# A change to a kernel

A Trainium2 kernel in Tile for eight cores. Each change is traced through the code before it is run; then its result is given, and at the end why.

## The inputs

From the reference program:

~~~python
kernel_name = 'mk_prb_d1_jaxref_r8_70d9e1'
~~~

The reference program's inputs, by name, type and shape, before any split over the cores:

~~~text
L0_attn_hidden_states: bfloat16 [1, 2048, 256]
L0_attn_Wq: bfloat16 [256, 256]
L0_attn_bq: bfloat16 [256]
L0_attn_Wk: bfloat16 [256, 256]
L0_attn_bk: bfloat16 [256]
L0_attn_Wv: bfloat16 [256, 256]
L0_attn_bv: bfloat16 [256]
L0_attn_Wo: bfloat16 [256, 256]
L0_attn_bo: bfloat16 [256]
L0_ffn_router_w: bfloat16 [8, 256]
L0_ffn_gate_w: bfloat16 [8, 176, 256]
L0_ffn_up_w: bfloat16 [8, 176, 256]
L0_ffn_down_w: bfloat16 [8, 256, 176]
~~~

## The kernel

This version passes the check below.

~~~python
import math
import numpy as np
import concourse.bass as bass
import concourse.tile as tile
from concourse import mybir
BF = mybir.dt.bfloat16
F32 = mybir.dt.float32
ACT = mybir.ActivationFunctionType
ALU = mybir.AluOpType
AX = mybir.AxisListType
N_CORES = 8
SEQ, HID, HEADS, HD = 2048, 256, 16, 16
E, I = 8, 176
IC = I // 2
START = math.ceil(0.1 * SEQ)
RECENT = math.ceil(0.25 * SEQ)
TOK = SEQ // N_CORES
SLOT0 = 2
SLOTS = [2, 3, 4, 5, 6, 7]
NKEY = {s: 128 for s in SLOTS}
NKEY[7] = START - 128
FRAC = 0.4375
SPAN = 304.0
GROUP = [list(range(N_CORES))]
EW = 2 * 2 * I + 2 * HID
CON = 128 + 128 + E + 2 + 4
def input_shard_spec():
    cores = ("core_a", "core_b", "hbm")
    return {
        "L0_ffn_gate_w": (cores, None, None),
        "L0_ffn_up_w": (cores, None, None),
        "L0_ffn_down_w": (cores, None, None),
    }
def _tables():
    import ml_dtypes
    theta = 1.0 / 10000.0 ** (np.arange(0, HD, 2, dtype=np.float32) / HD)
    d = np.arange(HD)
    sign = np.where(d % 2 == 0, 1.0, -1.0)
    tab = np.zeros((N_CORES, 128, 3, 2, HD), np.float32)
    p = np.arange(128)
    for r in range(N_CORES):
        for t, tok in enumerate((((r + 10) % 16) * 128 + p, r * TOK + 2 * p, r * TOK + 2 * p + 1)):
            ang = tok.astype(np.float32)[:, None] * theta[d // 2][None, :]
            tab[r, :, t, 0] = np.cos(ang)
            tab[r, :, t, 1] = np.sin(ang) * sign
    con = np.zeros((128, CON), np.float32)
    con[:, :128] = np.eye(128)
    for j in range(4):
        con[32 * j:32 * j + 16, 128 + 32 * j + 16] = -FRAC
        con[32 * j:32 * j + 16, 128 + 32 * j + 17] = -(1.0 - FRAC)
    con[:, 256:256 + E] = np.arange(E)
    row = np.arange(128) % 32
    con[:, 256 + E] = np.where(row == 17, SPAN, 0.0)
    con[:, 257 + E] = np.where(row == 17, 0.0, 3e38)
    return tab.astype(ml_dtypes.bfloat16), con.astype(ml_dtypes.bfloat16)
def kernel(tc: tile.TileContext, ins: dict, outs: list) -> None:
    nc = tc.nc
    x = ins["L0_attn_hidden_states"][0]
    out = outs[0][0]
    tab_np, con_np = _tables()
    tab_d = nc.inline_tensor(tab_np, name="rope")
    con_d = nc.inline_tensor(con_np, name="consts")
    def flat(ap):
        return ap.rearrange("p a b -> p (a b)")
    eng = mybir.EngineType
    with (
        tc.manual_schedule(engines={eng.PE, eng.Activation, eng.DVE, eng.Pool}),
        tc.sbuf_pool(name="big", bufs=1) as sb,
        tc.sbuf_pool(name="work", bufs=2) as wk,
        tc.sbuf_pool(name="pp", bufs=6) as pp,
        tc.psum_pool(name="ps", bufs=3) as ps,
        tc.psum_pool(name="po", bufs=1) as po,
        tc.psum_pool(name="pm", bufs=1) as pm,
    ):
        def spsum(shape, dt, nm):
            return ps.tile(shape, dt, tag="s", name=nm)
        def mpsum(shape, dt, nm):
            return pm.tile(shape, dt, tag="m", name=nm)
        nc.scalar.preload_act_table_set("natural_log_exp_and_others")
        con = sb.tile([128, CON], BF, name="con")
        xs = sb.tile([128, 3, HID], BF, name="xs")
        tab = sb.tile([128, 3, 2, HD], BF, name="tab")
        w_k = sb.tile([128, 2, HID], BF, name="w_k")
        w_q = sb.tile([128, 2, HID], BF, name="w_q")
        w_v = sb.tile([128, 2, HID], BF, name="w_v")
        w_o = sb.tile([128, 2, HID], BF, name="w_o")
        brow = sb.tile([1, 4, HID], BF, name="brow")
        rw = sb.tile([E, HID], BF, name="rw")
        wg = sb.tile([IC, 2, HID], BF, name="wg")
        wu = sb.tile([IC, 2, HID], BF, name="wu")
        wd = sb.tile([128, 2, I], BF, name="wd")
        def wload(eng, dst, nm):
            eng.dma_start(out=dst[:], in_=ins[nm][:, :].rearrange("(t p) d -> p t d", p=128))
        def bload(eng, i, nm):
            eng.dma_start(out=brow[:, i, :], in_=ins[nm][None, :])
        pid = nc.sync.partition_id()
        nc.scalar.dma_start(out=con[:], in_=con_d[:, :])
        wload(nc.scalar, w_k, "L0_attn_Wk")
        kblk = (pid + 10) & 15
        nc.sync.dma_start(out=xs[:, 0, :], in_=x[bass.ds(kblk * 128, 128), :])
        nc.sync.dma_start(out=xs[:, 1:3, :], in_=x[bass.ds(pid * TOK, TOK), :].rearrange("(p t) d -> p t d", t=2))
        nc.sync.dma_start(out=tab[:], in_=tab_d[bass.ds(pid, 1), :, :, :, :].rearrange("o p a b c -> (o p) a b c"))
        wload(nc.scalar, w_q, "L0_attn_Wq")
        wload(nc.scalar, w_v, "L0_attn_Wv")
        bload(nc.gpsimd, 0, "L0_attn_bk")
        bload(nc.gpsimd, 1, "L0_attn_bq")
        bload(nc.gpsimd, 2, "L0_attn_bv")
        nc.sync.dma_start(out=wg[:], in_=ins["L0_ffn_gate_w"][0].rearrange("(c p) d -> p c d", p=IC))
        nc.sync.dma_start(out=wu[:], in_=ins["L0_ffn_up_w"][0].rearrange("(c p) d -> p c d", p=IC))
        nc.sync.dma_start(out=wd[:], in_=ins["L0_ffn_down_w"][0].rearrange("(c p) i -> p c i", p=128))
        nc.gpsimd.dma_start(out=rw[:], in_=ins["L0_ffn_router_w"][:, :])
        bload(nc.gpsimd, 3, "L0_attn_bo")
        wload(nc.sync, w_o, "L0_attn_Wo")
        ident = con[:, 0:128]
        maskc = con[:, 128:256]
        eps = sb.tile([128, 1], F32, name="eps")
        nc.vector.memset(eps[:], 1e-5)
        ones = sb.tile([128, 128], BF, name="ones")
        nc.vector.memset(ones[:], 1.0)
        kpad = sb.tile([128, HEADS, 32], BF, name="kpad")
        nc.vector.memset(kpad[:], 0.0)
        nc.vector.memset(kpad[:, :, 16:18], 1.0)
        qpad = sb.tile([128, 2, HEADS, 32], BF, name="qpad")
        nc.vector.memset(qpad[:], 0.0)
        ew = sb.tile([128, EW], BF, name="ew")
        nc.vector.memset(ew[:, 4 * I:], 0.0)
        vx = sb.tile([128, HEADS, 32], BF, name="vx")
        nc.gpsimd.memset(vx[:], 1.0)
        wop = sb.tile([128, 2, HEADS, 32], BF, name="wop")
        scr = sb.tile([1, 8], BF, name="scr")
        st = sb.tile([128, 3, 6], F32, name="st")
        mv = sb.tile([128, 3, 2], F32, name="mv")
        lnv = sb.tile([128, 3], F32, name="lnv")
        rstd = sb.tile([128, 3], F32, name="rstd")
        xn = sb.tile([128, 3, HID], BF, name="xn")
        def stats(t):
            nc.vector.bn_stats(out=st[:, t, :], in_=xs[:, t, :])
        def aggr(t):
            nc.vector.bn_aggr(out=mv[:, t, :], in_=st[:, t, :])
        def rs(t0, t1):
            nc.scalar.activation(lnv[:, t0:t1], mv[:, t0:t1, 1], ACT.Ln, bias=eps[:])
            nc.scalar.activation(rstd[:, t0:t1], lnv[:, t0:t1], ACT.Exp, scale=-0.5)
        def norm(t):
            nc.vector.tensor_scalar(
                out=xn[:, t, :], in0=xs[:, t, :], scalar1=mv[:, t, 0:1], scalar2=rstd[:, t:t + 1],
                op0=ALU.subtract, op1=ALU.mult,
            )
        def wT(w, nm):
            p = spsum([128, 2, HID], BF, nm + "_ps")
            for hc in range(2):
                for et in range(2):
                    nc.tensor.transpose(p[:, hc, et * 128:(et + 1) * 128], w[:, et, hc * 128:(hc + 1) * 128], ident)
            t = sb.tile([128, 2, HID], BF, name=nm)
            nc.scalar.copy(t[:], p[:])
            return t
        def tok_T(srcs, nm):
            n = len(srcs)
            p = spsum([128, 2, n, 128], BF, nm + "_ps")
            for hc in range(2):
                for k, s in enumerate(srcs):
                    nc.tensor.transpose(p[:, hc, k, :], s[:, hc * 128:(hc + 1) * 128], ident)
            t = sb.tile([128, 2, n, 128], BF, name=nm)
            nc.scalar.copy(t[:], p[:])
            return t
        def project(dst, xt, t, w, b):
            nc.tensor.matmul(dst, lhsT=ones[0:1, :], rhs=brow[0:1, b, :], start=True, stop=False)
            for hc in range(2):
                nc.tensor.matmul(dst, lhsT=xt[:, hc, t, :], rhs=w[:, hc, :], start=False, stop=hc == 1)
        def rope_mul(src, n, t0, k):
            t = wk.tile([128, 2, HEADS, HD], BF, name=f"rope{k}")
            nc.vector.tensor_tensor(
                out=t[:, 0:n], in0=src.rearrange("p n (h d) -> p n h d", d=HD),
                in1=tab[:, t0:t0 + n, k, :][:, :, None, :].broadcast_to([128, n, HEADS, HD]), op=ALU.mult,
            )
            return t
        def rope_add(dst, tt, n):
            u, v, o = (z.rearrange("p n h (d two) -> p n h d two", two=2) for z in (tt[0][:, 0:n], tt[1][:, 0:n], dst))
            for b in range(2):
                nc.vector.tensor_add(o[:, :, :, :, b], u[:, :, :, :, b], v[:, :, :, :, 1 - b])
        wkT = wT(w_k, "wkT")
        stats(0)
        aggr(0)
        rs(0, 1)
        stats(1)
        stats(2)
        norm(0)
        xkT = tok_T([xn[:, 0, :]], "xkT")
        aggr(1)
        aggr(2)
        rs(1, 3)
        norm(1)
        norm(2)
        kps = spsum([128, 1, HID], F32, "kps")
        project(kps[:, 0, :], xkT, 0, wkT, 0)
        wqT = wT(w_q, "wqT")
        xqT = tok_T([xn[:, t, :] for t in (1, 2)], "xqT")
        rope_add(kpad[:, None, :, 0:HD], [rope_mul(kps[:], 1, 0, k) for k in range(2)], 1)
        ktp = spsum([128, 4, 128], BF, "ktp")
        for m in range(4):
            nc.tensor.transpose(ktp[:, m, :], kpad[:, 4 * m:4 * m + 4, :], ident)
        kown = sb.tile([128, 4, 128], BF, name="kown")
        nc.scalar.copy(kown[:, 0:2, :], ktp[:, 0:2, :])
        nc.scalar.copy(kown[:, 2:4, :], ktp[:, 2:4, :])
        qps = spsum([128, 2, HID], F32, "qps")
        for t in range(2):
            project(qps[:, t, :], xqT, t, wqT, 1)
        qr = [rope_mul(qps[:], 2, 1, 0)]
        sown = sb.tile([128, 8], BF, name="sown")
        nc.vector.tensor_reduce(out=sown[:, 0:4], in_=kown[:], axis=AX.X, op=ALU.max)
        nc.vector.tensor_reduce(out=sown[:, 4:8], in_=kown[:], axis=AX.X, op=ALU.min)
        wvT = wT(w_v, "wvT")
        vps = mpsum([128, 1, HID], F32, "vps")
        project(vps[:, 0, :], xkT, 0, wvT, 2)
        nc.scalar.copy(vx[:, :, 0:HD], vps[:, 0, :].rearrange("p (h d) -> p h d", d=HD))
        qr.append(rope_mul(qps[:], 2, 1, 1))
        rope_add(qpad[:, :, :, 0:HD], qr, 2)
        qT = spsum([128, 4, TOK], F32, "qT")
        for m in range(4):
            for t in range(2):
                nc.tensor.matmul(
                    qT[:, m, t * 128:(t + 1) * 128], lhsT=qpad[:, t, 4 * m:4 * m + 4, :], rhs=ident,
                    start=t == 0 and m % 2 == 0, stop=False, skip_group_check=True,
                )
        q0 = sb.tile([128, 4, TOK], BF, name="q0")
        qn = sb.tile([128, 4, TOK], BF, name="qn")
        for a, b in ((0, 2), (2, 0)):
            nc.vector.tensor_copy(q0[:, a:a + 2, :], qT[:, a:a + 2, :])
            nc.scalar.activation(qn[:, b:b + 2, :], qT[:, b:b + 2, :], ACT.Relu, scale=-1.0)
        gup = mpsum([128, 2, 2 * I], BF, "gup")
        for k, w in enumerate((wg, wu)):
            for ic in range(2):
                for hc in range(2):
                    nc.tensor.transpose(
                        gup[:, hc, k * I + ic * IC:k * I + (ic + 1) * IC],
                        w[:, ic, hc * 128:(hc + 1) * 128], con[0:IC, 0:IC],
                    )
        nc.scalar.copy(ew[:, 0:4 * I].rearrange("p (c f) -> p c f", c=2), gup[:])
        dnp = mpsum([IC, 2, HID], BF, "dnp")
        for hc in range(2):
            for ic in range(2):
                nc.tensor.transpose(dnp[:, ic, hc * 128:(hc + 1) * 128], wd[:, hc, ic * IC:(ic + 1) * IC], ident)
        nc.scalar.copy(ew[0:IC, 4 * I:EW].rearrange("p (c f) -> p c f", c=2), dnp[:])
        def gathered(shape, nm):
            return sb.tile([128, N_CORES] + shape, BF, name=nm)
        kall = [gathered([256], f"kall{i}") for i in range(2)]
        vall = [gathered([256], f"vall{i}") for i in range(2)]
        sall = gathered([8], "sall")
        ewa = gathered([4 * I], "ewa")
        ewd = gathered([2 * HID], "ewd")
        parts = [
            (kall[0], flat(kown[:, 0:2, :])), (sall, sown[:]), (vall[0], flat(vx[:, 0:8, :])),
            (kall[1], flat(kown[:, 2:4, :])), (vall[1], flat(vx[:, 8:16, :])),
            (ewa, ew[:, 0:4 * I]), (ewd, ew[:, 4 * I:]),
        ]
        with tc.collective(replica_groups=GROUP, shared_outs=[d[:] for d, _ in parts], sems=len(parts)) as cc:
            incs = [
                cc.remote_dma_broadcast_einops(dst[:], src, remote_sem=s, repeat="R p f -> S p R f")
                for (dst, src), s in zip(parts, cc.sems)
            ]
            for k, ((dst, _), s, inc) in enumerate(zip(parts, cc.sems, incs)):
                cc.wait_inc(s, inc, acquire=[dst[:]])
                nc.gpsimd.memset(scr[0:1, k:k + 1], 0.0)
                if k == 1:
                    nc.gpsimd.memset(wop[:], 0.0)
                    nc.gpsimd.tensor_copy(wop[:, :, :, 0:HD], w_o[:].rearrange("p c (h d) -> p c h d", d=HD))
        kst = sb.tile([128, 2, 4], F32, name="kst")
        nc.vector.tensor_reduce(
            out=kst[:, 0, :], in_=sall[:, SLOT0:, 0:4].rearrange("p r m -> p m r"), axis=AX.X, op=ALU.max)
        nc.vector.tensor_reduce(
            out=kst[:, 1, :], in_=sall[:, SLOT0:, 4:8].rearrange("p r m -> p m r"), axis=AX.X, op=ALU.min)
        nc.vector.tensor_sub(kst[:, 1, :], kst[:, 0, :], kst[:, 1, :])
        qa = [sb.tile([128, TOK], BF, name=f"qa{m}") for m in range(4)]
        def shift(m):
            kd = wk.tile([128, 2, 128], BF, name="kd")
            for k, src in enumerate((q0, qn)):
                nc.vector.tensor_scalar_mul(kd[:, k, :], maskc, kst[:, k, m:m + 1])
                nc.tensor.matmul(
                    qT[:, m, :], lhsT=kd[:, k, :], rhs=src[:, m, :], start=False, stop=k == 1, skip_group_check=True
                )
            nc.vector.tensor_scalar(
                out=qa[m][:], in0=qT[:, m, :], scalar1=con[:, 256 + E:257 + E], scalar2=con[:, 257 + E:258 + E],
                op0=ALU.add, op1=ALU.min,
            )
        otile = {}
        obuf = [sb.tile([128, TOK], BF, name=f"ob{m}") for m in range(4)]
        obT = [sb.tile([128, 8, 32], BF, name=f"obT{k}") for k in range(2)]
        for t in obT:
            nc.gpsimd.memset(t[:], 0.0)
        lmin = sb.tile([128, 4], F32, name="lmin")
        PAIRS = ((2, 3), (4, 5), (6, 7))
        def scores(m, pair):
            s = [spsum([128, 2, 2, TOK], F32, "sc") for _ in range(2)]
            for ci, c in enumerate(pair):
                for j in (2, 3, 0, 1):
                    nc.tensor.matmul(
                        s[j // 2][:, j % 2, ci, :],
                        lhsT=kall[m // 2][32 * j:32 * j + 32, c, (m % 2) * 128:(m % 2 + 1) * 128],
                        rhs=qa[m][32 * j:32 * j + 32, :], start=ci == 0, stop=ci == 1, tile_position=(32 * j, 0),
                        skip_group_check=True,
                    )
            return s
        def exps(s):
            p = []
            for k in range(2):
                t = pp.tile([128, 2, 2, TOK], BF, name="p")
                nc.scalar.activation(
                    t[:].rearrange("p a b c -> p (a b c)"), s[k][:].rearrange("p a b c -> p (a b c)"), ACT.Exp, scale=0.25
                )
                p.append(t)
            return p
        def pv(m, pair, p):
            if m not in otile:
                otile[m] = po.tile([128, TOK], F32, tag="o", name="o")
            o = otile[m]
            for ci, c in enumerate(pair):
                n = NKEY[c]
                for j in range(4):
                    h = 4 * (m % 2) + j
                    nc.tensor.matmul(
                        o[32 * j:32 * j + 32, :], lhsT=vall[m // 2][0:n, c, 32 * h:32 * h + 32],
                        rhs=p[j // 2][0:n, j % 2, ci, :],
                        start=c == SLOTS[0], stop=c == SLOTS[-1], tile_position=(0, 32 * j), skip_group_check=True,
                    )
        def finish_half(m):
            ot = wk.tile([128, 8, 32], F32, name="ot")
            nc.vector.transpose(ot[:].rearrange("p a b -> p (a b)"), otile[m][:])
            rl = wk.tile([128, 8], F32, name="rl")
            nc.vector.tensor_scalar_max(rl[:], ot[:, :, 16], 1e-35)
            nc.vector.tensor_reduce(out=lmin[:, m:m + 1], in_=rl[:], axis=AX.X, op=ALU.min)
            nc.vector.reciprocal(rl[:], rl[:])
            nc.vector.tensor_tensor(
                out=obT[m % 2][:, :, 0:HD], in0=ot[:, :, 0:HD], in1=rl[:, :, None].broadcast_to([128, 8, HD]), op=ALU.mult)
            nc.vector.transpose(obuf[m][:], flat(obT[m % 2][:]))
        fill = []
        def piece(cost):
            def add(fn):
                fill.append((cost, fn))
                return fn
            return add
        rT = sb.tile([128, 2, E], BF, name="rT")
        xrT = sb.tile([128, 2, 2, 128], BF, name="xrT")
        cs = sb.tile([128, E], F32, name="cs")
        lg = sb.tile([128, 2, E], F32, name="lg")
        top = sb.tile([128, 2, 8], F32, name="top")
        idx = sb.tile([128, 2, 8], mybir.dt.uint32, name="idx")
        idxf = sb.tile([128, 2], F32, name="idxf")
        oh = sb.tile([128, 2, E], BF, name="oh")
        dd = sb.tile([128, 2], F32, name="dd")
        wt = sb.tile([128, 2], F32, name="wt")
        ohT = sb.tile([8, 2, 128], BF, name="ohT")
        mask_d = nc.dram_tensor("mask_d", [E, TOK], BF)
        mk = sb.tile([128, E, TOK], BF, name="mk")
        woT = sb.tile([128, 4, HID], BF, name="woT")
        @piece(1)
        def _():
            rtp = mpsum([128, 2, E], BF, "rtp")
            for hc in range(2):
                nc.tensor.transpose(rtp[:, hc, :], rw[:, hc * 128:(hc + 1) * 128], con[0:E, 0:E])
            nc.vector.tensor_copy(rT[:], rtp[:])
        @piece(2)
        def _():
            xrp = mpsum([128, 2, 2, 128], BF, "xrp")
            for hc in range(2):
                for t in range(2):
                    nc.tensor.transpose(xrp[:, hc, t, :], xs[:, 1 + t, hc * 128:(hc + 1) * 128], ident)
            nc.vector.tensor_copy(xrT[:], xrp[:])
        @piece(2)
        def _():
            lgp = mpsum([128, 3, E], F32, "lgp")
            for t in range(2):
                for hc in range(2):
                    nc.tensor.matmul(lgp[:, t, :], lhsT=xrT[:, hc, t, :], rhs=rT[:, hc, :], start=hc == 0, stop=hc == 1)
            for hc in range(2):
                nc.tensor.matmul(lgp[:, 2, :], lhsT=ones[:], rhs=rT[:, hc, :], start=hc == 0, stop=hc == 1)
            nc.vector.tensor_scalar_mul(cs[:], lgp[:, 2, :], -1.0)
            for t in range(2):
                nc.vector.scalar_tensor_tensor(
                    out=lg[:, t, :], in0=cs[:], scalar=mv[:, 1 + t, 0:1], in1=lgp[:, t, :], op0=ALU.mult, op1=ALU.add
                )
            for t in range(2):
                nc.vector.max(out=top[:, t, :], in_=lg[:, t, :])
            for t in range(2):
                nc.vector.max_index(out=idx[:, t, :], in_max=top[:, t, :], in_values=lg[:, t, :])
            nc.vector.tensor_copy(idxf[:], idx[:, :, 0])
            for t in range(2):
                nc.vector.tensor_scalar(
                    out=oh[:, t, :], in0=con[:, 256:256 + E], scalar1=idxf[:, t:t + 1], scalar2=None, op0=ALU.is_equal
                )
            nc.vector.tensor_sub(dd[:], top[:, :, 1], top[:, :, 0])
            nc.vector.tensor_mul(dd[:], dd[:], rstd[:, 1:3])
        @piece(1)
        def _():
            ohp = mpsum([8, 2, 128], BF, "ohp")
            for t in range(2):
                nc.tensor.transpose(ohp[:, t, :], oh[:, t, :], ident)
            nc.vector.tensor_copy(ohT[:], ohp[:])
            nc.sync.dma_start(out=mask_d[:, :], in_=flat(ohT[:]))
            nc.sync.dma_start(out=mk[:], in_=mask_d[:, :][None, :, :].broadcast_to([128, E, TOK]))
        @piece(3)
        def _():
            wop_ps = mpsum([128, 4, HID], BF, "wop_ps")
            for m in range(4):
                for et in range(2):
                    nc.tensor.transpose(wop_ps[:, m, et * 128:(et + 1) * 128], wop[:, et, 4 * m:4 * m + 4, :], ident)
            nc.vector.tensor_copy(woT[:], wop_ps[:])
            nc.scalar.activation(wt[:], dd[:], ACT.Exp)
            nc.vector.tensor_scalar_add(wt[:], wt[:], 1.0)
            nc.vector.reciprocal(wt[:], wt[:])
        xm = [sb.tile([128, 2, TOK], BF, name=f"xm{e}") for e in range(E)]
        def mask_x(e):
            nc.vector.tensor_tensor(
                out=xm[e][:], in0=xqT[:].rearrange("p c t k -> p c (t k)"),
                in1=mk[:, e, :][:, None, :].broadcast_to([128, 2, TOK]), op=ALU.mult,
            )
        actT = sb.tile([128, 2, TOK], BF, name="actT")
        nc.gpsimd.memset(actT[:], 0.0)
        am = [sb.tile([128, 2, TOK], BF, name=f"am{e}") for e in range(E)]
        def mask_a(e):
            nc.vector.tensor_tensor(
                out=am[e][:], in0=actT[:], in1=mk[:, e, :][:, None, :].broadcast_to([128, 2, TOK]), op=ALU.mult)
        gu = {}
        gsb = [sb.tile([128, 2, I], F32, name=f"gsb{t}") for t in range(2)]
        sgs = [sb.tile([128, I], F32, name=f"sg{t}") for t in range(2)]
        def gate_up(t, e):
            if e == 0:
                gu[t] = mpsum([128, 2, I], F32, "gu")
            if t == 0:
                mask_x(e)
            for hc in range(2):
                nc.tensor.matmul(
                    flat(gu[t][:]), lhsT=xm[e][:, hc, t * 128:(t + 1) * 128],
                    rhs=ewa[:, e, hc * 2 * I:(hc + 1) * 2 * I],
                    start=e == 0 and hc == 0, stop=e == E - 1 and hc == 1,
                )
            if e == E - 1:
                nc.vector.tensor_copy(gsb[t][:], gu[t][:])
        def silu_exp(t):
            nc.scalar.activation(sgs[t][:], gsb[t][:, 0, :], ACT.Exp, scale=-1.0)
        def silu(t):
            sg = sgs[t]
            nc.vector.tensor_scalar_add(sg[:], sg[:], 1.0)
            nc.vector.reciprocal(sg[:], sg[:])
            nc.vector.scalar_tensor_tensor(
                out=gsb[t][:, 0, :], in0=gsb[t][:, 0, :], scalar=wt[:, t:t + 1], in1=sg[:], op0=ALU.mult, op1=ALU.mult)
            act = wk.tile([128, I], BF, name="act")
            nc.vector.tensor_mul(act[:], gsb[t][:, 1, :], gsb[t][:, 0, :])
            ap = mpsum([IC, 2, 128], BF, "actp")
            for ic in range(2):
                nc.tensor.transpose(ap[:, ic, :], act[:, ic * IC:(ic + 1) * IC], ident)
            nc.vector.tensor_copy(actT[0:IC, :, t * 128:(t + 1) * 128], ap[:])
        for t in range(2):
            for e in range(E):
                fill.append((2, lambda t=t, e=e: gate_up(t, e)))
        fill.append((0, None))
        fill.append((1, lambda: (silu_exp(0), silu_exp(1))))
        fill.append((0, None))
        fill.append((1, lambda: (silu(0), silu(1))))
        fill.append((0, None))
        ymoe = sb.tile([128, 2, HID], F32, name="ymoe")
        ytile = {}
        def down(e):
            if e == 0:
                ytile["y"] = mpsum([128, 2, HID], F32, "y")
            y = ytile["y"]
            mask_a(e)
            for t in range(2):
                for ic in range(2):
                    nc.tensor.matmul(
                        y[:, t, :], lhsT=am[e][:, ic, t * 128:(t + 1) * 128],
                        rhs=ewd[:, e, ic * HID:(ic + 1) * HID],
                        start=e == 0 and t == 0 and ic == 0, stop=False, skip_group_check=True,
                    )
            if e == E - 1:
                for t in range(2):
                    nc.tensor.matmul(
                        y[:, t, :], lhsT=ones[0:1, :], rhs=brow[0:1, 3, :], start=False, stop=True, skip_group_check=True)
                nc.vector.tensor_add(ymoe[:], y[:], xs[:, 1:3, :])
        for e in range(E):
            fill.append((4, lambda e=e: down(e)))
        def run_fill(budget):
            while fill and budget > 0:
                c, fn = fill.pop(0)
                if fn is None:
                    return
                fn()
                budget -= c
        units = [(m, pair) for m in range(4) for pair in PAIRS]
        shift(0)
        s = scores(*units[0])
        for m in range(1, 4):
            shift(m)
        for u, (m, pair) in enumerate(units):
            p = exps(s)
            run_fill(4 if u else 1)
            if u + 1 < len(units):
                s = scores(*units[u + 1])
            run_fill(3 if u else 0)
            pv(m, pair, p)
            if pair == PAIRS[-1]:
                finish_half(m)
        while fill:
            run_fill(100)
        z = mpsum([128, 2, HID], F32, "z")
        for m in range(4):
            for t in range(2):
                nc.tensor.matmul(
                    z[:, t, :], lhsT=obuf[m][:, t * 128:(t + 1) * 128], rhs=woT[:, m, :],
                    start=m == 0 and t == 0, stop=m == 3, skip_group_check=True,
                )
        res = sb.tile([128, 2, HID], BF, name="res")
        allr = [sb.tile([128, N_CORES, HID], BF, name=f"allr{t}") for t in range(2)]
        nc.vector.tensor_add(res[:, 0, :], z[:, 0, :], ymoe[:, 0, :])
        nc.vector.tensor_add(res[:, 1, :], z[:, 1, :], ymoe[:, 1, :])
        with tc.collective(replica_groups=GROUP, shared_outs=[a[:] for a in allr], sems=2) as cc:
            incs = [
                cc.remote_dma_broadcast_einops(allr[t][:], res[:, t, :], remote_sem=cc.sems[t], repeat="R p f -> S p R f")
                for t in range(2)
            ]
            for t in range(2):
                cc.wait_inc(cc.sems[t], incs[t], acquire=[allr[t][:]])
                nc.gpsimd.memset(scr[0:1, t:t + 1], 0.0)
        o4 = out.rearrange("(r p t) d -> p r t d", p=128, t=2)
        for t in range(2):
            nc.sync.dma_start(out=o4[:, :, t, :], in_=allr[t][:])
~~~

## The check

Each version is built for the chip and then run in the instruction-level simulator with its race detector on. The run must end, and the outputs must be finite and agree with the reference within bounds. A version can fail by a data race, a semaphore race, a deadlock, NaN or inf, wrong values, a read of memory that it has not written, or a refusal by the build. The simulator fills memory that was never written with NaN and refuses most reads of bytes that still belong to an earlier tile. Tile gives a tile its slot at its first write; tiles of one tag take their slots in the order in which the code first writes them, while other ready work may be reordered; a deadlock over slots is found when the kernel is built. The race detector takes semaphore waits and drains, with what follows from them, as order. Queue order serves between TensorE's matmuls and transposes, except in the row-tile case below; on another engine it does not order a compute instruction's write after an earlier compute instruction's read, whatever the distance. It also counts as data races, when nothing orders them, two engines on one PSUM bank and 32-partition quadrant, reads included; two matmuls from different row tiles of one tiling mode into one bank and quadrant; and two Pool instructions in which different Q7 cores both read or both write the same 16 partitions, the cores being counted from each operand's start partition. A wait on an engine's compute instruction covers its earlier compute instructions. Most reads of SBUF or PSUM bytes last written under another tensor's name are refused, padding included.

## Change 1, to the kernel above

~~~diff
--- before.py
+++ after.py
@@ -101,7 +101,7 @@
         nc.sync.dma_start(out=xs[:, 1:3, :], in_=x[bass.ds(pid * TOK, TOK), :].rearrange("(p t) d -> p t d", t=2))
         nc.sync.dma_start(out=tab[:], in_=tab_d[bass.ds(pid, 1), :, :, :, :].rearrange("o p a b c -> (o p) a b c"))
         wload(nc.scalar, w_q, "L0_attn_Wq")
-        wload(nc.scalar, w_v, "L0_attn_Wv")
+        wload(nc.gpsimd, w_v, "L0_attn_Wv")
         bload(nc.gpsimd, 0, "L0_attn_bk")
         bload(nc.gpsimd, 1, "L0_attn_bq")
         bload(nc.gpsimd, 2, "L0_attn_bv")
@@ -145,14 +145,12 @@
                 out=xn[:, t, :], in0=xs[:, t, :], scalar1=mv[:, t, 0:1], scalar2=rstd[:, t:t + 1],
                 op0=ALU.subtract, op1=ALU.mult,
             )
-        def wT(w, nm):
+        def wT_ps(w, nm):
             p = spsum([128, 2, HID], BF, nm + "_ps")
             for hc in range(2):
                 for et in range(2):
                     nc.tensor.transpose(p[:, hc, et * 128:(et + 1) * 128], w[:, et, hc * 128:(hc + 1) * 128], ident)
-            t = sb.tile([128, 2, HID], BF, name=nm)
-            nc.scalar.copy(t[:], p[:])
-            return t
+            return p
         def tok_T(srcs, nm):
             n = len(srcs)
             p = spsum([128, 2, n, 128], BF, nm + "_ps")
@@ -166,66 +164,38 @@
             nc.tensor.matmul(dst, lhsT=ones[0:1, :], rhs=brow[0:1, b, :], start=True, stop=False)
             for hc in range(2):
                 nc.tensor.matmul(dst, lhsT=xt[:, hc, t, :], rhs=w[:, hc, :], start=False, stop=hc == 1)
-        def rope_mul(src, n, t0, k):
-            t = wk.tile([128, 2, HEADS, HD], BF, name=f"rope{k}")
+        def rope_mul(src, t0, k, nm):
+            t = sb.tile([128, HEADS, HD], BF, name=nm)
             nc.vector.tensor_tensor(
-                out=t[:, 0:n], in0=src.rearrange("p n (h d) -> p n h d", d=HD),
-                in1=tab[:, t0:t0 + n, k, :][:, :, None, :].broadcast_to([128, n, HEADS, HD]), op=ALU.mult,
+                out=t[:], in0=src.rearrange("p (h d) -> p h d", d=HD),
+                in1=tab[:, t0, k, :][:, None, :].broadcast_to([128, HEADS, HD]), op=ALU.mult,
             )
             return t
-        def rope_add(dst, tt, n):
-            u, v, o = (z.rearrange("p n h (d two) -> p n h d two", two=2) for z in (tt[0][:, 0:n], tt[1][:, 0:n], dst))
+        def rope_add(dst, tt):
+            u, v, o = (z.rearrange("p h (d two) -> p h d two", two=2) for z in (tt[0][:], tt[1][:], dst))
             for b in range(2):
-                nc.vector.tensor_add(o[:, :, :, :, b], u[:, :, :, :, b], v[:, :, :, :, 1 - b])
-        wkT = wT(w_k, "wkT")
+                nc.vector.tensor_add(o[:, :, :, b], u[:, :, :, b], v[:, :, :, 1 - b])
+        wkT = sb.tile([128, 2, HID], BF, name="wkT")
+        wqT = sb.tile([128, 2, HID], BF, name="wqT")
+        wvT = sb.tile([128, 2, HID], BF, name="wvT")
+        rT = sb.tile([128, 2, E], BF, name="rT")
+        xrT = sb.tile([128, 2, 2, 128], BF, name="xrT")
+        wk_ps = wT_ps(w_k, "wk")
+        nc.scalar.copy(wkT[:], wk_ps[:])
+        wq_ps = wT_ps(w_q, "wq")
         stats(0)
         aggr(0)
         rs(0, 1)
         stats(1)
         stats(2)
-        norm(0)
-        xkT = tok_T([xn[:, 0, :]], "xkT")
         aggr(1)
         aggr(2)
         rs(1, 3)
+        norm(0)
+        nc.vector.tensor_copy(wqT[:], wq_ps[:])
         norm(1)
         norm(2)
-        kps = spsum([128, 1, HID], F32, "kps")
-        project(kps[:, 0, :], xkT, 0, wkT, 0)
-        wqT = wT(w_q, "wqT")
-        xqT = tok_T([xn[:, t, :] for t in (1, 2)], "xqT")
-        rope_add(kpad[:, None, :, 0:HD], [rope_mul(kps[:], 1, 0, k) for k in range(2)], 1)
-        ktp = spsum([128, 4, 128], BF, "ktp")
-        for m in range(4):
-            nc.tensor.transpose(ktp[:, m, :], kpad[:, 4 * m:4 * m + 4, :], ident)
-        kown = sb.tile([128, 4, 128], BF, name="kown")
-        nc.scalar.copy(kown[:, 0:2, :], ktp[:, 0:2, :])
-        nc.scalar.copy(kown[:, 2:4, :], ktp[:, 2:4, :])
-        qps = spsum([128, 2, HID], F32, "qps")
-        for t in range(2):
-            project(qps[:, t, :], xqT, t, wqT, 1)
-        qr = [rope_mul(qps[:], 2, 1, 0)]
-        sown = sb.tile([128, 8], BF, name="sown")
-        nc.vector.tensor_reduce(out=sown[:, 0:4], in_=kown[:], axis=AX.X, op=ALU.max)
-        nc.vector.tensor_reduce(out=sown[:, 4:8], in_=kown[:], axis=AX.X, op=ALU.min)
-        wvT = wT(w_v, "wvT")
-        vps = mpsum([128, 1, HID], F32, "vps")
-        project(vps[:, 0, :], xkT, 0, wvT, 2)
-        nc.scalar.copy(vx[:, :, 0:HD], vps[:, 0, :].rearrange("p (h d) -> p h d", d=HD))
-        qr.append(rope_mul(qps[:], 2, 1, 1))
-        rope_add(qpad[:, :, :, 0:HD], qr, 2)
-        qT = spsum([128, 4, TOK], F32, "qT")
-        for m in range(4):
-            for t in range(2):
-                nc.tensor.matmul(
-                    qT[:, m, t * 128:(t + 1) * 128], lhsT=qpad[:, t, 4 * m:4 * m + 4, :], rhs=ident,
-                    start=t == 0 and m % 2 == 0, stop=False, skip_group_check=True,
-                )
-        q0 = sb.tile([128, 4, TOK], BF, name="q0")
-        qn = sb.tile([128, 4, TOK], BF, name="qn")
-        for a, b in ((0, 2), (2, 0)):
-            nc.vector.tensor_copy(q0[:, a:a + 2, :], qT[:, a:a + 2, :])
-            nc.scalar.activation(qn[:, b:b + 2, :], qT[:, b:b + 2, :], ACT.Relu, scale=-1.0)
+        wv_ps = wT_ps(w_v, "wv")
         gup = mpsum([128, 2, 2 * I], BF, "gup")
         for k, w in enumerate((wg, wu)):
             for ic in range(2):
@@ -234,12 +204,108 @@
                         gup[:, hc, k * I + ic * IC:k * I + (ic + 1) * IC],
                         w[:, ic, hc * 128:(hc + 1) * 128], con[0:IC, 0:IC],
                     )
+        xkT = tok_T([xn[:, 0, :]], "xkT")
+        nc.scalar.copy(wvT[:], wv_ps[:])
+        kps = spsum([128, HID], F32, "kps")
+        project(kps[:], xkT, 0, wkT, 0)
+        xqT = tok_T([xn[:, t, :] for t in (1, 2)], "xqT")
+        vps = po.tile([128, HID], F32, tag="o", name="vps")
+        project(vps[:], xkT, 0, wvT, 2)
+        nc.scalar.copy(vx[:, :, 0:HD], vps[:].rearrange("p (h d) -> p h d", d=HD))
         nc.scalar.copy(ew[:, 0:4 * I].rearrange("p (c f) -> p c f", c=2), gup[:])
+        rope_add(kpad[:, :, 0:HD], [rope_mul(kps[:], 0, k, f"kr{k}") for k in range(2)])
+        qps = spsum([128, 2, HID], F32, "qps")
+        project(qps[:, 0, :], xqT, 0, wqT, 1)
+        ktp = spsum([128, 4, 128], BF, "ktp")
+        for m in range(4):
+            nc.tensor.transpose(ktp[:, m, :], kpad[:, 4 * m:4 * m + 4, :], ident)
+        kown = sb.tile([128, 4, 128], BF, name="kown")
+        nc.scalar.copy(kown[:, 0:2, :], ktp[:, 0:2, :])
+        nc.scalar.copy(kown[:, 2:4, :], ktp[:, 2:4, :])
+        project(qps[:, 1, :], xqT, 1, wqT, 1)
+        qr = [[rope_mul(qps[:, 0, :], 1, k, f"qr0{k}") for k in range(2)]]
+        sown = sb.tile([128, 8], BF, name="sown")
+        nc.vector.tensor_reduce(out=sown[:, 0:4], in_=kown[:], axis=AX.X, op=ALU.max)
+        nc.vector.tensor_reduce(out=sown[:, 4:8], in_=kown[:], axis=AX.X, op=ALU.min)
+        qr.append([rope_mul(qps[:, 1, :], 2, k, f"qr1{k}") for k in range(2)])
+        for t in range(2):
+            rope_add(qpad[:, t, :, 0:HD], qr[t])
         dnp = mpsum([IC, 2, HID], BF, "dnp")
         for hc in range(2):
             for ic in range(2):
                 nc.tensor.transpose(dnp[:, ic, hc * 128:(hc + 1) * 128], wd[:, hc, ic * IC:(ic + 1) * IC], ident)
         nc.scalar.copy(ew[0:IC, 4 * I:EW].rearrange("p (c f) -> p c f", c=2), dnp[:])
+        xrp = spsum([128, 2, 2, 128], BF, "xrp")
+        for hc in range(2):
+            for t in range(2):
+                nc.tensor.transpose(xrp[:, hc, t, :], xs[:, 1 + t, hc * 128:(hc + 1) * 128], ident)
+        nc.scalar.copy(xrT[:], xrp[:])
+        rtp = mpsum([128, 2, E], BF, "rtp")
+        for hc in range(2):
+            nc.tensor.transpose(rtp[:, hc, :], rw[:, hc * 128:(hc + 1) * 128], con[0:E, 0:E])
+        nc.scalar.copy(rT[:], rtp[:])
+        qT = spsum([128, 4, TOK], F32, "qT")
+        qpos = [0, 2, 1, 3]
+        q0 = sb.tile([128, 4, TOK], BF, name="q0")
+        qn = sb.tile([128, 4, TOK], BF, name="qn")
+        def q_T(m):
+            for t in range(2):
+                nc.tensor.matmul(
+                    qT[:, qpos[m], t * 128:(t + 1) * 128], lhsT=qpad[:, t, 4 * m:4 * m + 4, :], rhs=ident,
+                    start=t == 0 and m < 2, stop=False, skip_group_check=True,
+                )
+        q_T(0)
+        q_T(1)
+        nc.scalar.copy(q0[:, 0, :], qT[:, 0, :])
+        nc.scalar.activation(qn[:, 0, :], qT[:, 0, :], ACT.Relu, scale=-1.0)
+        lgp = mpsum([128, 3, E], F32, "lgp")
+        for t in range(2):
+            for hc in range(2):
+                nc.tensor.matmul(lgp[:, t, :], lhsT=xrT[:, hc, t, :], rhs=rT[:, hc, :], start=hc == 0, stop=hc == 1)
+        for hc in range(2):
+            nc.tensor.matmul(lgp[:, 2, :], lhsT=ones[:], rhs=rT[:, hc, :], start=hc == 0, stop=hc == 1)
+        q_T(2)
+        q_T(3)
+        nc.scalar.copy(q0[:, 1, :], qT[:, 2, :])
+        nc.scalar.activation(qn[:, 1, :], qT[:, 2, :], ACT.Relu, scale=-1.0)
+        q23 = qT[:].rearrange("p (b h) k -> p h b k", b=2)[:, 1, :, :]
+        nc.scalar.copy(q0[:, 2:4, :], q23)
+        nc.scalar.activation(qn[:, 2:4, :], q23, ACT.Relu, scale=-1.0)
+        cs = sb.tile([128, E], F32, name="cs")
+        lg = sb.tile([128, 2, E], F32, name="lg")
+        top = sb.tile([128, 2, 8], F32, name="top")
+        idx = sb.tile([128, 2, 8], mybir.dt.uint32, name="idx")
+        idxf = sb.tile([128, 2], F32, name="idxf")
+        oh = sb.tile([128, 2, E], BF, name="oh")
+        dd = sb.tile([128, 2], F32, name="dd")
+        wt = sb.tile([128, 2], F32, name="wt")
+        ohT = sb.tile([8, 2, 128], BF, name="ohT")
+        mask_d = nc.dram_tensor("mask_d", [E, TOK], BF)
+        mk = sb.tile([128, E, TOK], BF, name="mk")
+        def router_top():
+            nc.vector.tensor_scalar_mul(cs[:], lgp[:, 2, :], -1.0)
+            for t in range(2):
+                nc.vector.scalar_tensor_tensor(
+                    out=lg[:, t, :], in0=cs[:], scalar=mv[:, 1 + t, 0:1], in1=lgp[:, t, :], op0=ALU.mult, op1=ALU.add
+                )
+            for t in range(2):
+                nc.vector.max(out=top[:, t, :], in_=lg[:, t, :])
+            for t in range(2):
+                nc.vector.max_index(out=idx[:, t, :], in_max=top[:, t, :], in_values=lg[:, t, :])
+        def router_mask():
+            nc.vector.tensor_copy(idxf[:], idx[:, :, 0])
+            for t in range(2):
+                nc.vector.tensor_scalar(
+                    out=oh[:, t, :], in0=con[:, 256:256 + E], scalar1=idxf[:, t:t + 1], scalar2=None, op0=ALU.is_equal
+                )
+            ohp = mpsum([8, 2, 128], BF, "ohp")
+            for t in range(2):
+                nc.tensor.transpose(ohp[:, t, :], oh[:, t, :], ident)
+            nc.vector.tensor_copy(ohT[:], ohp[:])
+            nc.sync.dma_start(out=mask_d[:, :], in_=flat(ohT[:]))
+            nc.sync.dma_start(out=mk[:], in_=mask_d[:, :][None, :, :].broadcast_to([128, E, TOK]))
+            nc.vector.tensor_sub(dd[:], top[:, :, 1], top[:, :, 0])
+            nc.vector.tensor_mul(dd[:], dd[:], rstd[:, 1:3])
         def gathered(shape, nm):
             return sb.tile([128, N_CORES] + shape, BF, name=nm)
         kall = [gathered([256], f"kall{i}") for i in range(2)]
@@ -264,6 +330,7 @@
                     nc.gpsimd.memset(wop[:], 0.0)
                     nc.gpsimd.tensor_copy(wop[:, :, :, 0:HD], w_o[:].rearrange("p c (h d) -> p c h d", d=HD))
         kst = sb.tile([128, 2, 4], F32, name="kst")
+        router_top()
         nc.vector.tensor_reduce(
             out=kst[:, 0, :], in_=sall[:, SLOT0:, 0:4].rearrange("p r m -> p m r"), axis=AX.X, op=ALU.max)
         nc.vector.tensor_reduce(
@@ -275,10 +342,10 @@
             for k, src in enumerate((q0, qn)):
                 nc.vector.tensor_scalar_mul(kd[:, k, :], maskc, kst[:, k, m:m + 1])
                 nc.tensor.matmul(
-                    qT[:, m, :], lhsT=kd[:, k, :], rhs=src[:, m, :], start=False, stop=k == 1, skip_group_check=True
+                    qT[:, qpos[m], :], lhsT=kd[:, k, :], rhs=src[:, m, :], start=False, stop=k == 1, skip_group_check=True
                 )
             nc.vector.tensor_scalar(
-                out=qa[m][:], in0=qT[:, m, :], scalar1=con[:, 256 + E:257 + E], scalar2=con[:, 257 + E:258 + E],
+                out=qa[m][:], in0=qT[:, qpos[m], :], scalar1=con[:, 256 + E:257 + E], scalar2=con[:, 257 + E:258 + E],
                 op0=ALU.add, op1=ALU.min,
             )
         otile = {}
@@ -288,10 +355,10 @@
             nc.gpsimd.memset(t[:], 0.0)
         lmin = sb.tile([128, 4], F32, name="lmin")
         PAIRS = ((2, 3), (4, 5), (6, 7))
-        def scores(m, pair):
+        def scores(m, pair, order=(2, 3, 0, 1)):
             s = [spsum([128, 2, 2, TOK], F32, "sc") for _ in range(2)]
             for ci, c in enumerate(pair):
-                for j in (2, 3, 0, 1):
+                for j in order:
                     nc.tensor.matmul(
                         s[j // 2][:, j % 2, ci, :],
                         lhsT=kall[m // 2][32 * j:32 * j + 32, c, (m % 2) * 128:(m % 2 + 1) * 128],
@@ -331,175 +398,116 @@
             nc.vector.tensor_tensor(
                 out=obT[m % 2][:, :, 0:HD], in0=ot[:, :, 0:HD], in1=rl[:, :, None].broadcast_to([128, 8, HD]), op=ALU.mult)
             nc.vector.transpose(obuf[m][:], flat(obT[m % 2][:]))
-        fill = []
-        def piece(cost):
-            def add(fn):
-                fill.append((cost, fn))
-                return fn
-            return add
-        rT = sb.tile([128, 2, E], BF, name="rT")
-        xrT = sb.tile([128, 2, 2, 128], BF, name="xrT")
-        cs = sb.tile([128, E], F32, name="cs")
-        lg = sb.tile([128, 2, E], F32, name="lg")
-        top = sb.tile([128, 2, 8], F32, name="top")
-        idx = sb.tile([128, 2, 8], mybir.dt.uint32, name="idx")
-        idxf = sb.tile([128, 2], F32, name="idxf")
-        oh = sb.tile([128, 2, E], BF, name="oh")
-        dd = sb.tile([128, 2], F32, name="dd")
-        wt = sb.tile([128, 2], F32, name="wt")
-        ohT = sb.tile([8, 2, 128], BF, name="ohT")
-        mask_d = nc.dram_tensor("mask_d", [E, TOK], BF)
-        mk = sb.tile([128, E, TOK], BF, name="mk")
         woT = sb.tile([128, 4, HID], BF, name="woT")
-        @piece(1)
-        def _():
-            rtp = mpsum([128, 2, E], BF, "rtp")
-            for hc in range(2):
-                nc.tensor.transpose(rtp[:, hc, :], rw[:, hc * 128:(hc + 1) * 128], con[0:E, 0:E])
-            nc.vector.tensor_copy(rT[:], rtp[:])
-        @piece(2)
-        def _():
-            xrp = mpsum([128, 2, 2, 128], BF, "xrp")
-            for hc in range(2):
-                for t in range(2):
-                    nc.tensor.transpose(xrp[:, hc, t, :], xs[:, 1 + t, hc * 128:(hc + 1) * 128], ident)
-            nc.vector.tensor_copy(xrT[:], xrp[:])
-        @piece(2)
-        def _():
-            lgp = mpsum([128, 3, E], F32, "lgp")
-            for t in range(2):
-                for hc in range(2):
-                    nc.tensor.matmul(lgp[:, t, :], lhsT=xrT[:, hc, t, :], rhs=rT[:, hc, :], start=hc == 0, stop=hc == 1)
-            for hc in range(2):
-                nc.tensor.matmul(lgp[:, 2, :], lhsT=ones[:], rhs=rT[:, hc, :], start=hc == 0, stop=hc == 1)
-            nc.vector.tensor_scalar_mul(cs[:], lgp[:, 2, :], -1.0)
-            for t in range(2):
-                nc.vector.scalar_tensor_tensor(
-                    out=lg[:, t, :], in0=cs[:], scalar=mv[:, 1 + t, 0:1], in1=lgp[:, t, :], op0=ALU.mult, op1=ALU.add
-                )
-            for t in range(2):
-                nc.vector.max(out=top[:, t, :], in_=lg[:, t, :])
-            for t in range(2):
-                nc.vector.max_index(out=idx[:, t, :], in_max=top[:, t, :], in_values=lg[:, t, :])
-            nc.vector.tensor_copy(idxf[:], idx[:, :, 0])
-            for t in range(2):
-                nc.vector.tensor_scalar(
-                    out=oh[:, t, :], in0=con[:, 256:256 + E], scalar1=idxf[:, t:t + 1], scalar2=None, op0=ALU.is_equal
-                )
-            nc.vector.tensor_sub(dd[:], top[:, :, 1], top[:, :, 0])
-            nc.vector.tensor_mul(dd[:], dd[:], rstd[:, 1:3])
-        @piece(1)
-        def _():
-            ohp = mpsum([8, 2, 128], BF, "ohp")
-            for t in range(2):
-                nc.tensor.transpose(ohp[:, t, :], oh[:, t, :], ident)
-            nc.vector.tensor_copy(ohT[:], ohp[:])
-            nc.sync.dma_start(out=mask_d[:, :], in_=flat(ohT[:]))
-            nc.sync.dma_start(out=mk[:], in_=mask_d[:, :][None, :, :].broadcast_to([128, E, TOK]))
-        @piece(3)
-        def _():
+        xm = [sb.tile([128, 2, TOK], BF, name=f"xm{e}") for e in range(E)]
+        actT = sb.tile([128, 2, TOK], BF, name="actT")
+        nc.gpsimd.memset(actT[:], 0.0)
+        am = [[sb.tile([128, 2, 128], BF, name=f"am{t}{e}") for e in range(E)] for t in range(2)]
+        gsb = [sb.tile([128, 2, I], F32, name=f"gsb{t}") for t in range(2)]
+        sgs = [sb.tile([128, I], F32, name=f"sg{t}") for t in range(2)]
+        ymoe = sb.tile([128, 2, HID], F32, name="ymoe")
+        act = [sb.tile([128, I], BF, name=f"act{t}") for t in range(2)]
+        gu = {}
+        def wo_T():
             wop_ps = mpsum([128, 4, HID], BF, "wop_ps")
             for m in range(4):
                 for et in range(2):
                     nc.tensor.transpose(wop_ps[:, m, et * 128:(et + 1) * 128], wop[:, et, 4 * m:4 * m + 4, :], ident)
             nc.vector.tensor_copy(woT[:], wop_ps[:])
+        def top_weight():
             nc.scalar.activation(wt[:], dd[:], ACT.Exp)
             nc.vector.tensor_scalar_add(wt[:], wt[:], 1.0)
             nc.vector.reciprocal(wt[:], wt[:])
-        xm = [sb.tile([128, 2, TOK], BF, name=f"xm{e}") for e in range(E)]
-        def mask_x(e):
-            nc.vector.tensor_tensor(
-                out=xm[e][:], in0=xqT[:].rearrange("p c t k -> p c (t k)"),
-                in1=mk[:, e, :][:, None, :].broadcast_to([128, 2, TOK]), op=ALU.mult,
+        def mask_x():
+            for e in range(E):
+                nc.vector.tensor_tensor(
+                    out=xm[e][:], in0=xqT[:].rearrange("p c t k -> p c (t k)"),
+                    in1=mk[:, e, :][:, None, :].broadcast_to([128, 2, TOK]), op=ALU.mult,
+                )
+        def mask_a(t):
+            for e in range(E):
+                nc.vector.tensor_tensor(
+                    out=am[t][e][:], in0=actT[:, :, t * 128:(t + 1) * 128],
+                    in1=mk[:, e, t * 128:(t + 1) * 128][:, None, :].broadcast_to([128, 2, 128]), op=ALU.mult)
+        def gate_up(t, e, hc):
+            if e == 0 and hc == 0:
+                gu[t] = mpsum([128, 2, I], F32, "gu")
+            nc.tensor.matmul(
+                flat(gu[t][:]), lhsT=xm[e][:, hc, t * 128:(t + 1) * 128],
+                rhs=ewa[:, e, hc * 2 * I:(hc + 1) * 2 * I],
+                start=e == 0 and hc == 0, stop=e == E - 1 and hc == 1,
             )
-        actT = sb.tile([128, 2, TOK], BF, name="actT")
-        nc.gpsimd.memset(actT[:], 0.0)
-        am = [sb.tile([128, 2, TOK], BF, name=f"am{e}") for e in range(E)]
-        def mask_a(e):
-            nc.vector.tensor_tensor(
-                out=am[e][:], in0=actT[:], in1=mk[:, e, :][:, None, :].broadcast_to([128, 2, TOK]), op=ALU.mult)
-        gu = {}
-        gsb = [sb.tile([128, 2, I], F32, name=f"gsb{t}") for t in range(2)]
-        sgs = [sb.tile([128, I], F32, name=f"sg{t}") for t in range(2)]
-        def gate_up(t, e):
-            if e == 0:
-                gu[t] = mpsum([128, 2, I], F32, "gu")
-            if t == 0:
-                mask_x(e)
-            for hc in range(2):
-                nc.tensor.matmul(
-                    flat(gu[t][:]), lhsT=xm[e][:, hc, t * 128:(t + 1) * 128],
-                    rhs=ewa[:, e, hc * 2 * I:(hc + 1) * 2 * I],
-                    start=e == 0 and hc == 0, stop=e == E - 1 and hc == 1,
-                )
-            if e == E - 1:
+            if e == E - 1 and hc == 1:
                 nc.vector.tensor_copy(gsb[t][:], gu[t][:])
-        def silu_exp(t):
-            nc.scalar.activation(sgs[t][:], gsb[t][:, 0, :], ACT.Exp, scale=-1.0)
         def silu(t):
             sg = sgs[t]
+            nc.scalar.activation(sg[:], gsb[t][:, 0, :], ACT.Exp, scale=-1.0)
             nc.vector.tensor_scalar_add(sg[:], sg[:], 1.0)
             nc.vector.reciprocal(sg[:], sg[:])
             nc.vector.scalar_tensor_tensor(
                 out=gsb[t][:, 0, :], in0=gsb[t][:, 0, :], scalar=wt[:, t:t + 1], in1=sg[:], op0=ALU.mult, op1=ALU.mult)
-            act = wk.tile([128, I], BF, name="act")
-            nc.vector.tensor_mul(act[:], gsb[t][:, 1, :], gsb[t][:, 0, :])
-            ap = mpsum([IC, 2, 128], BF, "actp")
+            nc.vector.tensor_mul(act[t][:], gsb[t][:, 1, :], gsb[t][:, 0, :])
+        def act_T(t):
+            if t == 0:
+                gu["y"] = mpsum([128, 2, HID], F32, "y")
+            ap = gu["y"][0:IC, 1, :].bitcast(BF)
             for ic in range(2):
-                nc.tensor.transpose(ap[:, ic, :], act[:, ic * IC:(ic + 1) * IC], ident)
-            nc.vector.tensor_copy(actT[0:IC, :, t * 128:(t + 1) * 128], ap[:])
-        for t in range(2):
-            for e in range(E):
-                fill.append((2, lambda t=t, e=e: gate_up(t, e)))
-        fill.append((0, None))
-        fill.append((1, lambda: (silu_exp(0), silu_exp(1))))
-        fill.append((0, None))
-        fill.append((1, lambda: (silu(0), silu(1))))
-        fill.append((0, None))
-        ymoe = sb.tile([128, 2, HID], F32, name="ymoe")
-        ytile = {}
-        def down(e):
-            if e == 0:
-                ytile["y"] = mpsum([128, 2, HID], F32, "y")
-            y = ytile["y"]
-            mask_a(e)
-            for t in range(2):
-                for ic in range(2):
-                    nc.tensor.matmul(
-                        y[:, t, :], lhsT=am[e][:, ic, t * 128:(t + 1) * 128],
-                        rhs=ewd[:, e, ic * HID:(ic + 1) * HID],
-                        start=e == 0 and t == 0 and ic == 0, stop=False, skip_group_check=True,
-                    )
-            if e == E - 1:
-                for t in range(2):
-                    nc.tensor.matmul(
-                        y[:, t, :], lhsT=ones[0:1, :], rhs=brow[0:1, 3, :], start=False, stop=True, skip_group_check=True)
-                nc.vector.tensor_add(ymoe[:], y[:], xs[:, 1:3, :])
-        for e in range(E):
-            fill.append((4, lambda e=e: down(e)))
+                nc.tensor.transpose(ap[:, ic * 128:(ic + 1) * 128], act[t][:, ic * IC:(ic + 1) * IC], ident)
+            nc.vector.tensor_copy(
+                actT[0:IC, :, t * 128:(t + 1) * 128], ap[:, 0:256].rearrange("p (c k) -> p c k", c=2))
+            mask_a(t)
+        def down(t, e, ic):
+            y = gu["y"]
+            nc.tensor.matmul(
+                y[:, t, :], lhsT=am[t][e][:, ic, :], rhs=ewd[:, e, ic * HID:(ic + 1) * HID],
+                start=e == 0 and ic == 0, stop=False, skip_group_check=True,
+            )
+            if e == E - 1 and ic == 1:
+                nc.tensor.matmul(
+                    y[:, t, :], lhsT=ones[0:1, :], rhs=brow[0:1, 3, :], start=False, stop=True, skip_group_check=True)
+                nc.vector.tensor_add(ymoe[:, t, :], y[:, t, :], xs[:, 1 + t, :])
+        fill = []
+        def pieces(*fns):
+            fill.extend(fns)
+        ei = [(e, k) for e in range(E) for k in range(2)]
+        pieces(*[(1, lambda e=e, k=k: gate_up(0, e, k)) for e, k in ei])
+        pieces(*[(1, lambda e=e, k=k: gate_up(1, e, k)) for e, k in ei[:5]])
+        pieces((0, lambda: silu(0)))
+        pieces(*[(1, lambda e=e, k=k: gate_up(1, e, k)) for e, k in ei[5:]])
+        pieces((2, lambda: act_T(0)), (0, lambda: silu(1)))
+        pieces(*[(1, lambda e=e, k=k: down(0, e, k)) for e, k in ei])
+        pieces((2, lambda: act_T(1)))
+        pieces(*[(1, lambda e=e, k=k: down(1, e, k)) for e, k in ei])
         def run_fill(budget):
             while fill and budget > 0:
                 c, fn = fill.pop(0)
-                if fn is None:
-                    return
                 fn()
                 budget -= c
         units = [(m, pair) for m in range(4) for pair in PAIRS]
         shift(0)
         s = scores(*units[0])
-        for m in range(1, 4):
-            shift(m)
+        shift(1)
+        router_mask()
+        shift(2)
+        shift(3)
         for u, (m, pair) in enumerate(units):
             p = exps(s)
-            run_fill(4 if u else 1)
+            if u >= 3:
+                run_fill(4)
             if u + 1 < len(units):
                 s = scores(*units[u + 1])
-            run_fill(3 if u else 0)
+            if u == 0:
+                top_weight()
+            if u == 1:
+                wo_T()
+            if u >= 3:
+                run_fill(4)
             pv(m, pair, p)
             if pair == PAIRS[-1]:
                 finish_half(m)
-        while fill:
-            run_fill(100)
+            if u == 2:
+                mask_x()
+        run_fill(1000)
         z = mpsum([128, 2, HID], F32, "z")
         for m in range(4):
             for t in range(2):
~~~

### Trace

**Step 1. Hunks, in order.**
- The `w_v` load moves from the ACT queue to the Pool queue.
- `wT` becomes `wT_ps`: it returns the PSUM tile, and the copy is left to the caller.
- `rope_mul`/`rope_add` work on one token block, with `sb` tiles `kr*`, `qr**` in place of the `wk` tags `rope0/1`.
- The prologue is reordered, and `vps` goes to pool `po`, tag "o". `xrp` (tag "s"), `rtp` and `lgp` (tag "m") move into it.
- `qT` is stored in the order `qpos = [0, 2, 1, 3]`, and ACT does all the `q0`/`qn` copies.
- The router is split into `router_top` and `router_mask`; `shift` indexes through `qpos`; `scores` gains `order`.
- The MoE pieces are rewritten: `am[t][e]`, `act_T` transposing into a bitcast part of `y`, `down(t, e, ic)`, and new fill budgets.

**Step 2. w_v load.** Does it still land before the first read? `wload(nc.gpsimd, w_v, ...)` is a plain bf16 copy, legal from Pool, and `wT_ps(w_v, "wv")` reads the tile, so Tile places the wait. Nothing on Pool before it depends on compute.

**Step 3. Tag "s", three slots.** The largest tile is `[128, 2, 2, 256]` F32, 4096 B or two banks, so 3 x 2 + 1 + 1 = 8 banks, as before. First writes run wk, wq, wv, xkT_ps, kps, xqT_ps, qps, ktp, xrp, qT, sc, sc. Can an in-order queue block on a slot?
- xkT_ps needs wk_ps freed: the `wkT` copy is first on ACT.
- kps can take the slot of wq_ps: the DVE `wqT` copy follows `norm(0)`, which needs only `rs(0, 1)`.
- xqT_ps has a free slot at the latest once wv_ps is freed: ACT copies `wvT` after `xkT`, which waits on PE transposes already issued.
- qps can take the slot of wv_ps, whose `wvT` copy `project(vps...)` needs anyway; ktp can take that of kps, freed by the two `rope_mul` whose result ktp needs anyway.
- xrp finds a slot free, xqT_ps having been copied by ACT earlier. qT takes that of ktp, freed by the two `kown` copies, which the `sown` reduces wait for ahead of `qpad`.
- sc takes those of qps and xrp; unit 1's scores wait on unit 0's exps and on `shift(3)`, both issued earlier.

No edge points forward.

**Step 4. Tags "m" and "o".** The order on "m" is gup, dnp, rtp, lgp, ohp, wop_ps, gu0, gu1, y, z. dnp waits for ACT's `ew` copy, which comes after the `vx` copy; that needs `project(vps...)`, which PE issues before dnp. rtp waits for the dnp copy. lgp waits for the `rT` copy, ahead of `q0` on ACT. ohp waits for `router_top`, ahead of `shift` on DVE. wop_ps waits for the `ohT` copy, gu0 for `woT`, gu1 for the `gsb[0]` copy, y for that of `gsb[1]`. On "o", vps is freed by the `vx` copy long before `pv(0)`. No cycle here either.

**Step 5. rope and q projection.** `kps[:]` is `[128, 256]`, viewed as `[128, 16, 16]`; `tab[:, t0, k, :][:, None, :]` broadcasts to the same shape. Tables 0, 1, 2 go to k, q0, q1, as they did. Each multiply has one PSUM and one SBUF input. `qps[:, 1, :]` opens with `start=True` in the bank holding the finished `qps[:, 0, :]`. Does that lose q0? The Trainium skill's PSUM page says first_mm clears bits and not data, and that group is complete. The DVE reads come after in code, so Tile orders them on the bank.

**Step 6. qT permutation.** Positions 0, 1 are bank 0 and 2, 3 are bank 1.
- m=0 writes position 0 with start at t=0, clearing bank 0; t=1 finds clear bits and overwrites.
- m=1 writes position 2 and clears bank 1.
- m=2 writes position 1 without start: clear columns, overwrite.
- m=3 writes position 3 likewise.

`start=t == 0 and m < 2` therefore clears each bank once, before any other data is there. In `q23`, index b*2+h at h=1 gives positions 1 and 3, which are m=2 and m=3, into `q0[:, 2:4, :]`. `q0[:, 1, :]` takes position 2, m=1. `shift` adds into and reads `qpos[m]`, where the bits are set, so it accumulates.

ACT reads bank 0 before `q_T(2)` writes position 1 of that bank. Is this a conflict? Both name the tile `qT`, and Tile serializes two engines on one bank of one tensor.

**Step 7. Router.** lgp holds three closed groups one after another in one bank; the later clears keep the earlier data. `xrT` and `rT` are written by ACT copies before lgp. PE runs shift(0), scores, shift(1), ohp, shift(2); DVE runs shift(0), shift(1), `oh`, `ohT`, shift(2). ohp waits on `oh`, `ohT` on ohp: straight. `dd` is written in `router_mask`, before `top_weight` at u=0. `mk` is loaded after the `mask_d` write and first read by `mask_x` at u=2.

**Step 8. gate_up and fill.** The first `run_fill(4)` is at u=3: e=0 and 1, both hc. `xm[0..7]` were all written at u=2. Costs are 16 + 16 + 2 + 16 + 2 + 16 = 68; nine units offer 72, and `run_fill(1000)` takes any remainder. `silu(0)` sits after five pieces of `gate_up(1)`; `gsb[0]` was copied at e=7, hc=1 of t=0, and `wt` at u=0. The lambdas bind `e` and `k`.

**Step 9. act_T inside y.** y is 2 KiB, one bank; `y[0:IC, 1, :]` is 1 KiB per partition, seen as BF. Transposes fill BF elements 0:256, even contiguous runs of 128 from 4-byte boundaries, so each lands at its own address. Input and output are both BF. Could they destroy a sum? A 2-byte transpose clears the bank's bits as first_mm does.
- act_T(0): no sum is open. DVE copies `ap` out, then `down(0, 0, 0)` starts `y[:, 0, :]`.
- The 16 `down(0)` pieces have no transpose into this bank between them; `silu(1)` no longer transposes.
- The last adds the bias and copies `y[:, 0, :]` to `ymoe`.
- act_T(1): `y[:, 0, :]` has already been read. Then `down(1, 0, 0)` has start and overwrites all of `y[:, 1, :]`, stale BF bytes included.

PE and DVE alternate on that bank under one tile, so Tile orders them. Whether the builder's `bitcast` scales the last dimension is not printed; elements 0:256 exist either way.

**Step 10. am and down.** `am[t][e]` reads `actT[:, :, t*128:...]`: rows 0..87 come from `act_T(t)`, rows 88..127 from the Pool memset. The unused `ewd` rows are zero from the memset of `ew`. The `am` bytes are 16 x 512 = 8 x 1024, unchanged; the other SBUF growth is small and the rope tags left `wk`. z waits on both `ymoe` adds.

**Step 11. Collective.** `kown`, `sown`, `vx` and `ew` are all written before it in code, and ACT, PE and DVE need nothing after it to produce them. The semaphores and waits are untouched.

**Step 12. Weighing.** No fault was followed to a failure. The riskiest new access is the transpose into y's second half; it is closed by the piece order (all `down(0)`, then `act_T(1)`, then `down(1)`) and by `start=e == 0 and ic == 0`. What remains is a builder objection to the bitcast view or to its grouping. The forecast is a pass.

Verdict before the run: it passes the check (chance of passing: 84 in 100).

### Result

The version passed the check.

## Why change 1 passed

A near version read memory that it had not written, or went out of bounds:

~~~text
concourse.bass_interp.WorkerFailure: Worker process crashed during simulation: 1 (exit code 1), 3 (exit code 1), 4 (exit code 1), 5 (exit code 1), 6 (exit code 1), 8 (exit code 1)
Worker 1 raised RuntimeError: Attempt to read data for sbuf tensor q0_285 (id: 46) accessed memory that's uninitialized
(The other workers' errors are in this exception's `raised`, and on stderr.)
~~~

From that version to this one:

~~~diff
--- before.py
+++ after.py
@@ -267,4 +267,9 @@
         q_T(2)
         q_T(3)
+        nc.scalar.copy(q0[:, 1, :], qT[:, 2, :])
+        nc.scalar.activation(qn[:, 1, :], qT[:, 2, :], ACT.Relu, scale=-1.0)
+        q23 = qT[:].rearrange("p (b h) k -> p h b k", b=2)[:, 1, :, :]
+        nc.scalar.copy(q0[:, 2:4, :], q23)
+        nc.scalar.activation(qn[:, 2:4, :], q23, ACT.Relu, scale=-1.0)
         cs = sb.tile([128, E], F32, name="cs")
         lg = sb.tile([128, 2, E], F32, name="lg")
~~~

The place that could most easily have broken is the filling of `q0` and `qn`. The change drops the loop `for a, b in ((0, 2), (2, 0))`, which filled both tiles by halves, and writes them piecemeal on ACT from a permuted `qT`. `shift(m)` reads `rhs=src[:, m, :]` for `q0` and `qn`, so all four slices need a writer under those names.

Slice 0 is written after `q_T(1)`. Slice 1 comes from `qT[:, 2, :]`, where `qpos[1]` is 2. Slices 2 and 3 come from `q23`, which picks positions 1 and 3, that is `qpos[2]` and `qpos[3]`. All four are covered, with the matching head group.

The near version lacks exactly the five lines that write slices 1 to 3 (one of them defines `q23`). Its message is a read of `q0_285` that is "uninitialized". The first such read in code order is likely the `q0` matmul of `shift(1)`; the message gives neither the instruction nor the slice. The deciding rule, that a read of never-written bytes is refused, comes from the check and the message.

The other risk, `act_T` transposing into `y`, holds by piece order: each half's transposes precede its `down` sums, and `y[:, 0, :]` is read out before `act_T(1)` clears the bank's bits.

The trace in hindsight. Step 6 decided it: it matched `qpos` with `q0[:, 1, :]` and with `q23` giving "positions 1 and 3, which are m=2 and m=3". It did not set out the check that every slice of both `q0` and `qn` has a writer, and step 12 ranked the transpose into `y` as the riskiest access, whereas the near run failed at `q0`. The recounts hold: 68 units of cost against 72 offered, eight banks, 8192 bytes of `am` before and after. The pass settles the open doubt of step 12: the builder accepts the `bitcast(BF)` view of `y` and its grouping. It settles nothing about the chip.

To carry over. When one full-tile copy loop is replaced by slice copies from a permuted source, list every slice that is later read, for each destination tile, and find its writer and its source position.
